# A change to a kernel

A Trainium2 kernel in raw Bass. Each change is traced through the code before it is run; then its result is given, and at the end why.

## The inputs

From the reference program:

~~~python
kernel_name = 'mk_conv_seq_d4_conv_nchw512_r2_d4b286'
~~~

The reference program's inputs, by name, type and shape:

~~~text
x: float32 [1, 256, 32, 32]
L0_conv_w_qkv: float32 [384, 256]
L0_conv_w_proj: float32 [256, 128]
L0_conv_b_proj: float32 [256]
L0_conv_pos_bias: float32 [1, 8, 16, 16]
L0_conv_gamma: float32 [256]
L0_conv_beta: float32 [256]
L1_conv_gn_gamma: float32 [256]
L1_conv_gn_beta: float32 [256]
L1_conv_wq: float32 [256, 256]
L1_conv_bq: float32 [256]
L1_conv_wk: float32 [256, 256]
L1_conv_bk: float32 [256]
L1_conv_wv: float32 [256, 256]
L1_conv_bv: float32 [256]
L1_conv_wo: float32 [256, 256]
L1_conv_bo: float32 [256]
L2_conv_gamma: float32 [256]
L2_conv_beta: float32 [256]
L2_conv_w_qkv: float32 [768, 256]
L2_conv_b_qkv: float32 [768]
L2_conv_w_proj: float32 [256, 256]
L2_conv_b_proj: float32 [256]
L3_conv_Wq: float32 [128, 256]
L3_conv_bq: float32 [128]
L3_conv_Wk: float32 [128, 256]
L3_conv_bk: float32 [128]
L3_conv_Wv: float32 [256, 256]
L3_conv_bv: float32 [256]
L3_conv_Ws: float32 [32, 256]
L3_conv_bs: float32 [32]
L3_conv_We: float32 [32, 256]
L3_conv_be: float32 [32]
~~~

## The kernel

This version passes the check below. Parts that the changes do not touch are left out, as marked.

~~~python
from contextlib import ExitStack
import concourse.bass as bass
from concourse import mybir
F32 = mybir.dt.float32
F32R = mybir.dt.float32r
ALU = mybir.AluOpType
ACT = mybir.ActivationFunctionType
AX = mybir.AxisListType
P = 128
C = 256
KC = C // P
N = 1024
HALF = 512
NH = 8
TILES = N // P
DP = 32
LAYERS = 3
HEAD_DIM = (16, 32, 32)
HEADS_B = 4
BLOCKS = 2 * NH // HEADS_B
UNITS_L = BLOCKS * HEADS_B
STEPS = UNITS_L * TILES
LEAD = 16
A_RING = 4
A_FOUR = (9, 45, 45)
B_RING = 3
PAIRS = TILES // 2
E_SLOTS = 34
SUM_UNITS = 6
SUM_SLOTS = 2 * SUM_UNITS + 4
SLOTS = 5
POS_ROWS = 4
SHIFT_ROW = P - 2
NORM_GROUP = 8
EPS_LN = 1e-5
EPS_GN = (None, 1e5, 1e-5)
# ... lines 37 to 40 left out
RES = 16
W_COLS = (3 * 128 + C, 4 * C, 4 * C)
FOLDED = BLOCKS - 1
REC_STEPS = (66, 94, 117)
PER_ROW = HALF // DP
LEAD_GROWTH = (1, 3, 5, 7)
VALUE_STEPS = ((29, 37, 45, 53), (61, 69, 77, 85), (93, 101, 107, 115))
DEN_STEPS = (49, 81, 111)
OBIAS_STEP = 118
LAST_STEP = 124
OUT_STEPS = (112, 114, 121)
POOL_UNITS = 14
def unit_of(j):
    b, u = j // HEADS_B, j % HEADS_B
    g, f = b // 2, b % 2
    return b, u, g, f, HEADS_B * g + u
def lead_of(s):
    return LEAD + sum(step <= s for step in LEAD_GROWTH)
def maxima_at(s):
    return range(s + lead_of(s - 1) if s > -LEAD else 0, min(s + lead_of(s) + 1, STEPS))
def rows_step(j):
    return TILES * j - (10 if j > 2 else 6)
VALUES_AT = {s: (b, k) for b in range(BLOCKS - 1) for k, s in enumerate(VALUE_STEPS[b])}
ROWS_AT = {rows_step(j): j for j in range(UNITS_L)}
def slot_plan():
    free, done, plan, at = list(range(E_SLOTS)), 0, [], {}
    for s in range(STEPS):
        if not free:
            b, k = done // PAIRS, done % PAIRS
            free += [at[32 * b + 8 * u + t] for u in range(HEADS_B) for t in (2 * k, 2 * k + 1)]
            done += 1
        at[s] = free.pop(0)
        plan.append((at[s], done))
    return plan
def sum_slot(j, k):
    return 2 * (j % SUM_UNITS) + k if k < 2 else 2 * SUM_UNITS + 2 * (j % 2) + k - 2
def attention_chain(nc, x, xt, w0, w1, w2, w3, pos_bias, cols, row0, row3, out):
    ctx = ExitStack()
    with ctx:
        def sb(name, shape, dt=F32):
            return ctx.enter_context(nc.sbuf_tensor(name, shape, dt))
        def sem(name):
            return ctx.enter_context(nc.semaphore(name))
        X = sb("X", [P, KC, N])
        att = sb("att", [P, KC, N])
        XN = att
# ... lines 87 to 90 left out
        q_stack = sb("q_stack", [P, SLOTS, N], F32R)
        k_stack = sb("k_stack", [P, SLOTS, N], F32R)
        V = sb("V", [P, TILES, NH * DP])
        E = sb("E", [P, E_SLOTS, HALF])
        SUMS = sb("SUMS", [P, SUM_SLOTS, HALF])
        ones = sb("ones", [P, P])
# ... lines 97 to 101 left out
        W = [W0, W12, W12]
# ... lines 103 to 107 left out
        ident = sb("ident", [P, P])
        group_avg = sb("group_avg", [P, P])
# ... lines 110 to 130 left out
        posH = SUMS[0:NH, 8:10, :].rearrange("p a n -> p (a n)")
        posL = SUMS[0:NH, 10:12, :].rearrange("p a n -> p (a n)")
        Y = SUMS[:, 8:12, :].rearrange("p a (b c) -> p (a b) c", c=C)
        row0_sb = SUMS[:, 0, 0:C]
        XT = E[:, 0:5, :].rearrange("p a n -> p (a n)")[:, 0:TILES * (C + 1)].rearrange("p (t c) -> p t c", t=TILES)
        OUT = E[:, 8:12, :].rearrange("p (c a) n -> p c (a n)", c=KC)
        QK = V
        QK_prod = SUMS[:, 0:2, :].rearrange("p a (t d) -> p (a t) d", d=P)
        QS = att[:, 0, 0:TILES * L3_DIM].rearrange("p (t d) -> p t d", t=TILES)
# ... lines 140 to 145 left out
        banks = ctx.enter_context(nc.psum_tensor("banks", [P, 8, HALF], F32))
        S, M, PV = banks[:, 0:6, :], banks[:, 6, :], banks[:, 7, :]
        B = banks[:, 0:B_RING, :]
        A = banks[:, B_RING:B_RING + A_RING, :]
        B_PROJ, GAM, BET = [(0, 1), (12, 13), (24, 25)], [(2, 3), (14, 15), (26, 27)], [(4, 5), (16, 17), (28, 29)]
        BQ, BK, BV = [None, (6, 7), (18, 19)], [None, (8, 9), (20, 21)], [None, (10, 11), (22, 23)]
        BE = 30
        x_in, cols_in, w_in, w_v, w_o, pos_dma, row_in, out_dma = (
            [sem(f"x_in{i}") for i in range(2)], sem("cols_in"), [sem(f"w_in{l}") for l in range(4)], sem("w_v"),
            sem("w_o"), sem("pos_dma"), sem("row_in"), sem("out_dma"))
        const_set, ones_set, v_ones, stacks_clear = sem("const_set"), sem("ones_set"), sem("v_ones"), sem("stacks_clear")
        pool_chain, dve_chain = sem("pool_chain"), sem("dve_chain")
        pos_late = [sem(f"pos_late{i}") for i in range(NH - SLOTS)]
        pos_ready, pos_rows, one_rows_in = sem("pos_ready"), sem("pos_rows"), sem("one_rows_in")
        xn_ready = sem("xn_ready")
        proj_done, v_out, high_ready, split_ready = sem("proj_done"), sem("v_out"), sem("high_ready"), sem("split_ready")
        stack_dma = [sem(f"stack_dma{h}") for h in range(NH)]
        half_dma = sem("half_dma")
        second_dma = [sem(f"second_dma{h}") for h in range(HEADS_B)]
        a_done, a_used = sem("a_done"), sem("a_used")
# ... lines 166 to 191 left out
        UNITS = [[("q", 0, 0), ("k", 0, 0), ("k", 0, 1), ("q", 0, 1), ("v", 0, 4), ("v", 4, 4)]]
# ... lines 193 to 197 left out
        V0 = [sum(sum(x[0] == "v" for x in u) for u in UNITS[:l]) for l in range(LAYERS)]
        def qk_count(l, n):
            return QK0[l] + sum(x[0] != "v" for x in UNITS[l][:n + 1])
        def v_count(l, n):
            return V0[l] + sum(x[0] == "v" for x in UNITS[l][:n + 1])
        EARLY = (6, 4, 4)
        LATE_PE = [{}] + 2 * [{-15 + 2 * i: (4 + i // 2, i % 2) for i in range(16)}]
        LATE_ACT = [{}] + 2 * [{5: 8, 9: 9, 13: 10, 17: 11}]
        LATE_DVE = [{}] + 2 * [{7: 8, 11: 9, 15: 10, 19: 11}]
        def proj_bank(n):
            return (B[:, 0, :], B[:, 1, :], PV[:, :], M[:, :])[n] if n < 4 else (PV[:, :], M[:, :])[n % 2]
        def stack_count(l):
            return 16 * 6 * (l + 1)
        def second_count(l):
            return 16 * 3 * (l + 1)
        def half_count(l):
            return 16 * 3 * (l + 1)
        def maxima_tile(i):
            r = i % TILES
            return (r % 4, r // 4) if i < TILES else (r // 2, r % 2)
        def slot_of(h):
            return h % SLOTS
        E_PLAN = slot_plan()
        PAIRS_L = BLOCKS * PAIRS
        POOL_FIRST = (HEADS_B * (BLOCKS - 1), 0, 0)
        DVE_SUMS_L = (UNITS_L - POOL_UNITS) * (TILES - 1)
        def den_groups(l, b, k=1):
            return 2 * BLOCKS * l + 2 * b + k + 1 - 2 * (BLOCKS - 1)
        def dma_count(l, j):
            return 16 * (l * POOL_UNITS // 2 - (l > 0) * POOL_FIRST[0] // 2 + (j - POOL_FIRST[l]) // 2 + 1)
        def sum_count(l, j, k):
            return PAIRS * (l * POOL_UNITS - (l > 0) * POOL_FIRST[0] + j - POOL_FIRST[l]) + k + 1
        def unit_sum_count(l, j, t):
            return DVE_SUMS_L * l + (TILES - 1) * (j - POOL_UNITS) + t
        DENS_IN_RING = (0, BLOCKS - 2, BLOCKS - 2)
        def ring_of_rows(l, j):
            at = rows_step(j)
            return j + max(at, 0) + sum(d < at for d in DEN_STEPS[:DENS_IN_RING[l]])
        def ring_of_scores(l, s):
            return s + sum(rows_step(j) <= s for j in range(UNITS_L)) + sum(d < s for d in DEN_STEPS[:DENS_IN_RING[l]])
        def ring_of_den(l, b):
            return ring_of_scores(l, DEN_STEPS[b]) + 1
        def den_bank(l, b):
            return B[:, ring_of_den(l, b) % B_RING, :] if b < DENS_IN_RING[l] else M
        IN_RING = []
# ... lines 243 to 246 left out
        def maxima_plan(l):
            plan, last = [], {}
            for i in range(STEPS):
                bank = i % 3 if i < A_FOUR[l] else (i - A_FOUR[l] + 3) % A_RING
                plan.append((bank, last.get(bank)))
                last[bank] = i
            return plan
        A_PLAN = [maxima_plan(l) for l in range(LAYERS)]
        PV_OUTS = BLOCKS - 1
        DEN_OUTS = BLOCKS - 1
        def den_count(l, b):
            return DEN_OUTS * (l - 1) + b + 1
        def pv_count(l, b):
            return PV_OUTS * l + b + 1
        p0 = 3 * HEAD_DIM[0]
        OUT_BANK = (3, 5, 4, 0)
        QKS_BANK, XT_BANK = (1, 2), (3, 4)
        KE_BANK = (5, 0)
        FINAL = (1, 2, 3, 4)
        UNIT_ORDER = (0, 2, 1, 3)
        TURNED = (0, 1, 2, 3)
        def token_out(t):
            return S[:, t // 2, C * (t % 2):C * (t % 2 + 1)] if t < TILES // 2 else S[:, t - 2, 0:C]
        def token_pair_out(pair):
            return S[:, pair, :].rearrange("p (t c) -> p t c", c=C) if pair < 2 else S[:, 2 * pair - 2:2 * pair, 0:C]
        QUARTER = HALF // 2
        rec_rows = nc.dram_tensor("rec_rows", (P, PER_ROW), F32, kind="Internal").ap()
        block = ctx.enter_context(nc.Block())
        def head_row(l, h):
            return 16 * h if l == 0 else DP * (h % 4)
        first, second, both = slice(0, HALF), slice(HALF, N), slice(0, N)
        HIGH_Q, LOW_Q = ((0, qH), (1, qH)), ((2, qL),)
        HIGH_K, LOW_K = ((0, kH), (2, kH)), ((1, kL),)
        def load_q(eng, l, h, cs, done, parts=HIGH_Q + LOW_Q):
            p, d, slot = head_row(l, h), HEAD_DIM[l], slot_of(h)
            for blk, src in parts:
                eng.dma_start(q_stack[d * blk:d * (blk + 1), slot, cs].bitcast(F32),
                              src[p:p + d, cs].bitcast(F32)).then_inc(done, 16)
        def load_k(eng, l, h, cs, done, parts=HIGH_K + LOW_K):
            p, d, slot = head_row(l, h), HEAD_DIM[l], slot_of(h)
            for blk, src in parts:
                eng.dma_start(k_stack[d * blk:d * (blk + 1), slot, cs].bitcast(F32),
                              src[p:p + d, cs].bitcast(F32)).then_inc(done, 16)
        @block.sync
        def _(sp):
            sp.dma_start(W0[:, :, 0:2 * P], w0[:, :, 0:2 * P]).then_inc(w_in[0], 16)
            for half in range(2):
                sp.dma_start(X[:, :, HALF * half:HALF * (half + 1)],
                             x[:, :, HALF * half:HALF * (half + 1)].rearrange("c p n -> p c n")).then_inc(x_in[half], 16)
            sp.dma_start(W0[:, :, 2 * P:], w0[:, :, 2 * P:]).then_inc(w_v, 16)
            sp.wait_ge(stacks_clear, 3)
            def shift_rows(l, j):
                m = UNITS_L * l + j
                _, _, _, f, h = unit_of(j)
                sp.wait_ge(rows_out, m + 1)
                sp.dma_start(q_stack[SHIFT_ROW:P, slot_of(h), HALF * f:HALF * (f + 1)].bitcast(F32)
                             .rearrange("r (t c) -> r t c", t=4),
                             mHL[:, m % 2, :].bitcast(F32)).then_inc(shift_dma[m % 2], 16)
            def fold_sums(l, b):
                if l == 0:
                    sp.wait_ge(pv_out, pv_count(l, b))
                    src, row = pv_sb, DP // 2
                else:
                    sp.wait_ge(den_out, den_count(l, b))
                    src, row = den_sb, 0
                sp.dma_start(den_in[:, :], src[row:P:DP, :].rearrange("u (d n) -> u d n", n=PER_ROW)).then_inc(dens_folded, 16)
            def reciprocal_rows(l, b):
                sp.wait_ge(recs_folded, FOLDED * l + b + 1)
                sp.wait_ge(recs_spread, 16 * (FOLDED * l + b))
                sp.dma_start(rec_rows, rec_out[:, :]).then_inc(recs_rows, 16)
            def spread_reciprocals(l, b):
                sp.wait_ge(recs_rows, 16 * (FOLDED * l + b + 1))
                sp.wait_ge(att_ready, FOLDED * l + b)
                sp.wait_ge(att_tail, 2 * l)
                sp.dma_start(rec_sb[:, :],
                             rec_rows.rearrange("(u o d) n -> u o (d n)", u=HEADS_B, o=1)
                             .to_broadcast([HEADS_B, DP, HALF])).then_inc(recs_spread, 16)
            for l in range(LAYERS):
                if l:
                    sp.wait_ge(b_done, STEPS * l)
                sp.wait_ge(high_ready, QK0[l] + 1)
                load_q(sp, l, 0, first, stack_dma[0], HIGH_Q)
                sp.wait_ge(split_ready, QK0[l] + 1)
                load_q(sp, l, 0, first, stack_dma[0], LOW_Q)
                for half, cs, done in ((0, first, stack_dma[0]), (1, second, half_dma)):
                    sp.wait_ge(high_ready, QK0[l] + 2 + half)
                    load_k(sp, l, 0, cs, done, HIGH_K)
                    sp.wait_ge(split_ready, QK0[l] + 2 + half)
                    load_k(sp, l, 0, cs, done, LOW_K)
                for h in (1, 2):
                    load_q(sp, l, h, first, stack_dma[h])
                    load_k(sp, l, h, both, stack_dma[h])
                shift_rows(l, 0)
                load_q(sp, l, 3, first, stack_dma[3])
                load_k(sp, l, 3, both, stack_dma[3])
                sp.wait_ge(split_ready, QK0[l] + 4)
                for h in (0, 1):
# ... lines 344 to 349 left out
                if l == 0:
                    sp.dma_start(W12[:, :, :], w1).then_inc(w_in[1], 16)
                    sp.dma_start(bias3[:, :], row3.to_broadcast([P, L3_COLS])).then_inc(row_in, 16)
                    sp.dma_start(row0_sb, row0.to_broadcast([P, C])).then_inc(xt_in, 16)
                if l == 1:
                    sp.dma_start(W3[:, :, :], w3).then_inc(w_in[3], 16)
# ... lines 356 to 359 left out
                for h in range(4, NH):
                    if h >= SLOTS:
                        shift_rows(l, h + 1)
                        sp.wait_ge(b_done, STEPS * l + 32 + TILES * (h - SLOTS + 1))
                    load_q(sp, l, h, both, stack_dma[h])
                    load_k(sp, l, h, both, stack_dma[h])
# ... lines 366 to 388 left out
                             OUT[:, n // 2, HALF * (n % 2):HALF * (n % 2 + 1)]).then_inc(out_dma, 16)
            sp.wait_ge(out_dma, 64)
        @block.gpsimd
        def _(pool):
            pool.dma_start(pos_in[:, :, :], pos_bias[0]).then_inc(pos_dma, 16)
            pool.memset(ones[:, :], 1.0).then_inc(ones_set, 1)
            pool.memset(k_stack[:, :, :].bitcast(F32), 0.0).then_inc(stacks_clear, 1)
            pool.wait_ge(ones_set, 1)
            pool.wait_ge(stacks_clear, 3)
            for dst, r in ((q_stack, p0), (k_stack, p0 + 2), (k_stack, SHIFT_ROW)):
                pool.dma_start(dst[r:r + 2, :, :].bitcast(F32), ones[0:2 * SLOTS * N // P, :]).then_inc(one_rows_in, 16)
            pool.memset(ident[:, :], 0.0).then_inc(pool_chain, 1)
            pool.memset(V[:, :, :], 1.0).then_inc(v_ones, 1)
            pool.memset(group_avg[:, :], 1.0 / NORM_GROUP).then_inc(pool_chain, 1)
            pool.memset(eps[:, 0:1], EPS_LN).then_inc(const_set, 1)
            pool.memset(eps[:, 1:2], EPS_GN[1]).then_inc(const_set, 1)
            pool.memset(eps[:, 2:3], EPS_GN[2]).then_inc(const_set, 1)
            pool.wait_ge(pool_chain, 2)
            pool.affine_select(out=ident[:, :], in_=ident[:, :], compare_op=ALU.not_equal, fill=1.0, base=0,
                               pattern=[[-1, P]], channel_multiplier=1).then_inc(const_set, 1)
            ga = group_avg[:, :].rearrange("p (g j) -> p g j", j=NORM_GROUP)
            pool.affine_select(out=ga, in_=ga, compare_op=ALU.is_ge, fill=0.0, base=0,
                               pattern=[[-NORM_GROUP, P // NORM_GROUP], [0, NORM_GROUP]],
                               channel_multiplier=1).then_inc(pool_chain, 1)
            pool.wait_ge(pool_chain, 3)
            pool.affine_select(out=ga, in_=ga, compare_op=ALU.is_ge, fill=0.0, base=NORM_GROUP - 1,
                               pattern=[[NORM_GROUP, P // NORM_GROUP], [0, NORM_GROUP]],
                               channel_multiplier=-1).then_inc(const_set, 1)
            for part, src in enumerate((posH, posL)):
                pool.wait_ge(pos_ready, part + 1)
                for dst, r in ((q_stack, p0 + 2 + part), (k_stack, p0 + part)):
                    pool.dma_start(dst[r:r + 1, 0:SLOTS, :].bitcast(F32), src[0:SLOTS, :]).then_inc(pos_rows, 16)
            def load_pos(h):
                pool.wait_ge(b_done, 32 + TILES * (h - SLOTS + 1))
                for part, src in enumerate((posH, posL)):
                    for dst, r in ((q_stack, p0 + 2 + part), (k_stack, p0 + part)):
                        pool.dma_start(dst[r:r + 1, slot_of(h), :].bitcast(F32), src[h:h + 1, :]).then_inc(pos_late[h - SLOTS], 16)
            def normalise(l, b):
                g, f = b // 2, b % 2
                pool.wait_ge(recs_spread, 16 * (FOLDED * l + b + 1))
                pool.wait_ge(pv_out, pv_count(l, b))
                pool.tensor_tensor(att[:, g, HALF * f:HALF * (f + 1)], pv_sb[:, :], rec_sb[:, :],
                                   ALU.mult).then_inc(att_ready, 1)
# ... lines 432 to 463 left out
        def _(act):
            act.dma_start(col[:, :], cols).then_inc(cols_in, 16)
            act.wait_ge(ones_set, 1)
            act.activation(q_stack[:, 2:SLOTS, :],
                           ones[:, 0:1].to_broadcast([P, (SLOTS - 2) * N]).rearrange("p (h n) -> p h n", n=N),
                           ACT.Copy, scale=0.0).then_inc(stacks_clear, 1)
            def project_out(l, n):
                kind, c, half = UNITS[l][n]
                act.wait_ge(proj_done, UNIT0[l] + n + 1)
                src = proj_bank(n)
                if kind == "v":
                    t, tiles = c, half
                    if l == 0:
                        act.activation(V[:, t:t + tiles, :].rearrange("p t (h d) -> p t h d", d=DP)[:, :, :, 0:16],
                                       src.rearrange("p (t h d) -> p t h d", t=tiles, d=16),
                                       ACT.Copy).then_inc(v_out, 1)
                    else:
                        act.activation(V[:, t:t + tiles, :], src.rearrange("p (t d) -> p t d", t=tiles),
                                       ACT.Copy).then_inc(v_out, 1)
                    return
                high = (qH if kind == "q" else kH)[:, HALF * half:HALF * (half + 1)]
                if c:
                    act.wait_ge(half_dma, half_count(l))
                    for h in range(HEADS_B):
                        act.wait_ge(stack_dma[h], stack_count(l))
                        if kind == "q":
                            act.wait_ge(second_dma[h], second_count(l))
                scale = 0.25 if kind == "q" and l == 0 else 1.0
                bias = 0.0
                if l:
                    i = (BQ if kind == "q" else BK)[l][c]
                    bias = col[:, i:i + 1]
                act.activation(high, src, ACT.Identity, bias=bias, scale=scale).then_inc(high_ready, 1)
            def shift_out(l, j):
                m = UNITS_L * l + j
                act.wait_ge(rows_done, m + 1)
                if m >= 2:
                    act.wait_ge(shift_dma[m % 2], 16 * (m // 2))
                act.activation(mHL[:, m % 2, :], B[0:8, ring_of_rows(l, j) % B_RING, 0:P], ACT.Copy).then_inc(rows_out, 1)
            def probabilities(l, s):
                v = STEPS * l + s
                slot, freed = E_PLAN[s]
                if freed:
                    act.wait_ge(pv_done, PAIRS_L * l + freed)
                if freed and l:
                    b, k = (freed - 1) // PAIRS, (freed - 1) % PAIRS
                    act.wait_ge(sum_ready, sum_count(l, HEADS_B * (b + 1) - 1, k))
                act.wait_ge(b_done, v + 1)
                act.activation(E[:, slot, :], B[:, ring_of_scores(l, s) % B_RING, :], ACT.Exp,
                               scale=1.0 if l == 0 else float(HEAD_DIM[l]) ** -0.5).then_inc(e_ready, 1)
            def numerators_out(l, b):
                act.wait_ge(pv_done, PAIRS_L * l + PAIRS * (b + 1))
                act.wait_ge(att_ready, FOLDED * l + b)
                act.activation(pv_sb[:, :], PV[:, :], ACT.Copy).then_inc(pv_out, 1)
            def denominators_out(l, b):
                act.wait_ge(den_done, den_groups(l, b))
                act.wait_ge(dens_folded, 16 * (FOLDED * l + b))
                act.activation(den_sb[:, :], den_bank(l, b), ACT.Copy).then_inc(den_out, 1)
            NUMERATORS_AT = [{57: 0, 89: 1, 118 if l else 113: 2} for l in range(LAYERS)]
            DENOMINATORS_AT = [{}] + 2 * [{DEN_STEPS[0]: 0, DEN_STEPS[1]: 1, 113: 2}]
            for l in range(LAYERS):
                if l == 0:
                    act.wait_ge(cols_in, 16)
                if l == 1:
                    for half in range(2):
                        tiles = slice(TILES // 2 * half, TILES // 2 * (half + 1))
                        act.wait_ge(token_ready, TILES // 2 * (half + 1))
                        act.activation(rstd8[:, 0, tiles], token_mv[:, tiles, 1], ACT.Sqrt, bias=eps[:, 0:1]).then_inc(sd_ready, 1)
                    for i, u in enumerate(UNIT_ORDER):
                        c, cs = u // 2, slice(HALF * (u % 2), HALF * (u % 2 + 1))
                        act.wait_ge(y_turned, i + 1)
                        act.activation(X[:, c, cs], S[:, TURNED[i], :], ACT.Identity, scale=col[:, GAM[0][c]:GAM[0][c] + 1],
                                       bias=col[:, BET[0][c]:BET[0][c] + 1]).then_inc(ln_out, 1)
                if l:
# ... lines 538 to 541 left out
                for n in range(6):
                    if l == 0 and n == 4:
                        act.wait_ge(v_ones, 1)
                    project_out(l, n)
                shift_out(l, 0)
# ... lines 547 to 554 left out
                    if s in NUMERATORS_AT[l]:
                        numerators_out(l, NUMERATORS_AT[l][s])
                    if s in DENOMINATORS_AT[l]:
                        denominators_out(l, DENOMINATORS_AT[l][s])
                if l < 2:
                    if l == 0:
                        act.wait_ge(const_set, 5)
                    else:
                        act.wait_ge(eps_read, 2)
                    act.activation(spare[:, 0:1], eps[:, 0:1], ACT.Sqrt).then_inc(eps_read, 1)
            act.wait_ge(pv_done, PAIRS_L * LAYERS)
            act.wait_ge(sum_ready, sum_count(LAYERS - 1, POOL_UNITS - 1, PAIRS - 1))
            act.wait_ge(unit_sums, DVE_SUMS_L * LAYERS)
            act.activation(XT[:, :, C:C + 1], ones[:, 0:TILES].rearrange("p (t o) -> p t o", o=1), ACT.Copy).then_inc(xt_used, 1)
            for t in range(TILES):
                act.wait_ge(xt_done, t + 1)
                act.activation(XT[:, t, 0:C], S[:, XT_BANK[t % 2], 0:C], ACT.Copy).then_inc(xt_used, 1)
            act.wait_ge(gate_sums, TILES)
            act.activation(gate[:, 1, :], gate[:, 0, :], ACT.Exp, scale=-1.0 / 128).then_inc(gate_exp, 1)
            def key_out(half):
                cs = slice(HALF * half, HALF * (half + 1))
                act.wait_ge(ke_done, half + 1)
                act.activation(Ke[:, cs], S[L3_DIM:2 * L3_DIM, KE_BANK[half], :], ACT.Identity,
                               bias=col[L3_DIM:2 * L3_DIM, BE:BE + 1]).then_inc(ke_used, 1)
                act.activation(ke_stack[:, cs], S[0:L3_STACK, KE_BANK[half], :], ACT.Identity,
                               bias=col[0:L3_STACK, BE:BE + 1]).then_inc(ke_used, 1)
# ... lines 581 to 586 left out
            for u in (1, 3):
                act.wait_ge(vo_done, u + 1)
                act.activation(OUT[:, u // 2, HALF:N], S[:, FINAL[u], :], ACT.Copy).then_inc(fin_act, 1)
        @block.vector
        def _(dve):
            chain = [0]
            def link(ins):
                chain[0] += 1
                ins.then_inc(dve_chain, 1)
                dve.wait_ge(dve_chain, chain[0])
            dve.memset(q_stack[:, 0:2, :].bitcast(F32), 0.0).then_inc(stacks_clear, 1)
            dve.wait_ge(pos_dma, 16)
            pv_rows = pos_v[:, :, :].rearrange("p (y two) x -> p y two x", two=2)
            link(dve.tensor_scalar(pos_t[:, 0:RES, :], pos_in[:, :, :], 0.25, None, ALU.mult))
            link(dve.tensor_scalar(pos_t[:, RES:2 * RES, :], pos_in[:, :, :], 0.75, None, ALU.mult))
            quarter, most = pos_t[:, 0:RES, :], pos_t[:, RES:2 * RES, :]
            link(dve.tensor_tensor(pv_rows[:, 1:RES, 0, :], most[:, 1:RES, :], quarter[:, 0:RES - 1, :], ALU.add))
            link(dve.tensor_tensor(pv_rows[:, 0:RES - 1, 1, :], most[:, 0:RES - 1, :], quarter[:, 1:RES, :], ALU.add))
# ... lines 605 to 613 left out
            link(dve.tensor_copy(pos_x[:, :, RES - 1, 1], pos_v[:, :, RES - 1]))
            dve.tensor_copy(posH.bitcast(F32R), pos).then_inc(pos_ready, 1)
            dve.wait_ge(pos_ready, 1)
            dve.tensor_tensor(posL.bitcast(F32R), pos, posH, ALU.subtract).then_inc(pos_ready, 1)
            dve.wait_ge(cols_in, 16)
            def split(l, n):
                kind, c, half = UNITS[l][n]
                high, low = (qH, qL) if kind == "q" else (kH, kL)
                cs = slice(HALF * half, HALF * (half + 1))
                if l == 0:
                    scalar, op = (0.25 if kind == "q" else 1.0), ALU.mult
                else:
                    i = (BQ if kind == "q" else BK)[l][c]
                    scalar, op = col[:, i:i + 1], ALU.add
                dve.wait_ge(high_ready, qk_count(l, n))
                dve.scalar_tensor_tensor(out=low[:, cs], in0=proj_bank(n), scalar=scalar, in1=high[:, cs].bitcast(F32),
                                         op0=op, op1=ALU.subtract).then_inc(split_ready, 1)
# ... lines 631 to 650 left out
            def folded_reciprocals(l, b):
                n = FOLDED * l + b
                dve.wait_ge(dens_folded, 16 * (n + 1))
                dve.wait_ge(recs_rows, 16 * n)
                dve.reciprocal(rec_out[:, :], den_in[:, :]).then_inc(recs_folded, 1)
            def add_exps(l, j, t):
                slot, first = sum_slot(j, 0), E[:, E_PLAN[TILES * j][0], :]
                dve.wait_ge(e_ready, STEPS * l + TILES * j + t + 1)
                if t > 1:
                    dve.wait_ge(unit_sums, unit_sum_count(l, j, t - 1))
                elif l:
                    dve.wait_ge(den_done, den_groups(l, BLOCKS - 2))
                dve.tensor_tensor(SUMS[:, slot, :], SUMS[:, slot, :] if t > 1 else first, E[:, E_PLAN[TILES * j + t][0], :],
                                  ALU.add).then_inc(unit_sums, 1)
            def obias_of(l):
                dve.wait_ge(vb_done, l)
                dve.tensor_tensor(obias[:, :], M[:, 0:2], col[:, B_PROJ[l][0]:B_PROJ[l][1] + 1],
                                  ALU.add).then_inc(obias_set, 1)
            def last_block(l):
                dve.wait_ge(den_done, den_groups(l, BLOCKS - 1))
                for part in range(2):
                    cs = slice(QUARTER * part, QUARTER * (part + 1))
                    dve.reciprocal(last_rec[:, cs], M[:, cs]).then_inc(rec_ready, 1)
                dve.wait_ge(pv_done, PAIRS_L * (l + 1))
                for part in range(2):
                    cs = slice(QUARTER * part, QUARTER * (part + 1))
                    dve.wait_ge(rec_ready, 2 * l + part + 1)
                    dve.tensor_tensor(att[:, KC - 1, HALF + QUARTER * part:HALF + QUARTER * (part + 1)], PV[:, cs],
                                      last_rec[:, cs], ALU.mult).then_inc(att_tail, 1)
            def group_norm(l):
                g = gsmall
# ... lines 682 to 698 left out
            def unit_stats(u):
                dve.bn_stats(stats[:, u // 2, u % 2, :],
                             X[:, u // 2, HALF * (u % 2):HALF * (u % 2 + 1)]).then_inc(stats_in, 1)
            def residual_sum(l, i):
                u = UNIT_ORDER[i]
                c, cs = u // 2, slice(HALF * (u % 2), HALF * (u % 2 + 1))
                dve.wait_ge(out_done, 4 * l + i + 1)
                dve.scalar_tensor_tensor(out=X[:, c, cs], in0=S[:, OUT_BANK[u], :], scalar=obias[:, c:c + 1],
                                         in1=X[:, c, cs], op0=ALU.add, op1=ALU.add).then_inc(x_ready, 1)
            def token_sums(pair):
                dve.wait_ge(out_done, pair + 1)
                dve.tensor_tensor(Y[:, 2 * pair:2 * pair + 2, :], token_pair_out(pair),
                                  Y[:, 2 * pair:2 * pair + 2, :], ALU.add).then_inc(y_ready, 1)
                dve.wait_ge(y_ready, pair + 1)
                for t in (2 * pair, 2 * pair + 1):
                    dve.bn_stats(token_stats[:, t, :], Y[:, t, :]).then_inc(token_in, 1)
                for t in (2 * pair, 2 * pair + 1):
                    dve.wait_ge(token_in, t + 1)
                    dve.bn_aggr(token_mv[:, t, :], token_stats[:, t, :]).then_inc(token_ready, 1)
            def token_scale(half):
                tiles = slice(TILES // 2 * half, TILES // 2 * (half + 1))
                dve.wait_ge(sd_ready, half + 1)
                dve.reciprocal(rstd8[:, 1, tiles], rstd8[:, 0, tiles]).then_inc(rstd_ready, 1)
                dve.wait_ge(token_ready, TILES // 2 * (half + 1))
                dve.wait_ge(rstd_ready, half + 1)
                for t in range(TILES // 2 * half, TILES // 2 * (half + 1)):
                    dve.tensor_scalar(Y[:, t, :], Y[:, t, :], token_mv[:, t, 0:1], rstd8[:, 1, t:t + 1],
                                      ALU.subtract, ALU.mult).then_inc(y_scaled, 1)
# ... lines 727 to 766 left out
            dve.wait_ge(row_in, 16)
            dve.tensor_reduce(fold[:, :], ident[:, :].rearrange("p (g d) -> p d g", d=L3_DIM), AX.X, ALU.add).then_inc(fold_set, 1)
            for t in range(TILES):
                b = t % 2
# ... lines 771 to 786 left out
            def key_low(half):
                cs = slice(HALF * half, HALF * (half + 1))
                mid = slice(L3_DIM, 2 * L3_DIM)
                dve.wait_ge(ke_used, 2 * (half + 1))
                dve.tensor_tensor(ke_stack[mid, cs], Ke[:, cs], ke_stack[mid, cs].bitcast(F32),
                                  ALU.subtract).then_inc(ke_ready, 1)
# ... lines 793 to 815 left out
        def _(pe):
            def keep_warm(n):
                for _ in range(n):
                    pe.matmul(PV[:, 0:P], ones[:, :], ones[:, :], start=True, stop=True)
            def projection(l, n, chunks=range(2)):
                kind, c, half = UNITS[l][n]
                src = X if l == 0 else XN
                bank = proj_bank(n)
                if n >= 4 and 0 in chunks:
                    if UNITS[l][n - 2][0] == "v":
                        pe.wait_ge(v_out, v_count(l, n - 2))
                    else:
                        pe.wait_ge(split_ready, qk_count(l, n - 2))
                if kind == "v":
                    t, tiles = c, half
                    wide = HALF // tiles
                    for j in range(tiles):
                        if 2 * j // tiles not in chunks:
                            continue
                        for kc in range(KC):
                            mm = pe.matmul(bank[:, wide * j:wide * (j + 1)],
                                           src[:, kc, P * (t + j):P * (t + j + 1)],
                                           W[l][:, kc, 2 * wide:3 * wide], start=(kc == 0), stop=(kc == KC - 1))
                else:
                    wide = P if l == 0 else C
                    off = (0 if kind == "q" else wide) + P * c
                    for kc in chunks:
                        mm = pe.matmul(bank, W[l][:, kc, off:off + P],
                                       src[:, kc, HALF * half:HALF * (half + 1)],
                                       start=(kc == 0), stop=(kc == KC - 1))
                if 1 in chunks:
                    mm.then_inc(proj_done, 1)
            def scores_for_max(l, i):
# ... lines 849 to 851 left out
                if r == 0:
                    pe.wait_ge(stack_dma[h], stack_count(l))
                    if f and g == 0:
                        pe.wait_ge(second_dma[h], second_count(l))
                    if l == 0 and h >= SLOTS:
                        pe.wait_ge(pos_late[h - SLOTS], 16 * POS_ROWS)
                if i == HEADS_B:
                    pe.wait_ge(half_dma, half_count(l))
                bank, reader = A_PLAN[l][i]
                if reader is not None:
                    pe.wait_ge(a_used, STEPS * l + reader + 1)
                if i == A_FOUR[l]:
                    if l == 0:
                        pe.wait_ge(v_out, v_count(l, 5))
                    else:
                        pe.wait_ge(split_ready, qk_count(l, 11))
                t, half = maxima_tile(i)
                q0, k0 = HALF * f + P * t, HALF * half
                pe.matmul(A[:, bank, :], q_stack[0:SHIFT_ROW, slot, q0:q0 + P],
                          k_stack[0:SHIFT_ROW, slot, k0:k0 + HALF], start=True, stop=True).then_inc(a_done, 1)
            def ring_free(l, i):
                if i < B_RING:
                    return
                kind, at = IN_RING[l][i - B_RING]
                if kind == "den":
                    pe.wait_ge(den_out, den_count(l, at))
                elif kind == "rows":
                    pe.wait_ge(rows_out, UNITS_L * l + at + 1)
                else:
                    pe.wait_ge(e_ready, STEPS * l + at + 1)
            def transpose_max(l, j):
                m = UNITS_L * l + j
                pe.wait_ge(max_split, 3 * (m + 1))
                ring_free(l, ring_of_rows(l, j))
                pe.transpose(B[0:8, ring_of_rows(l, j) % B_RING, 0:P], maxHL[:, m % 2, 1:3, :].rearrange("p a t -> p (a t)").bitcast(F32),
                             ident[:, :]).then_inc(rows_done, 1)
            def scores(l, s):
                j, t = s // TILES, s % TILES
                _, _, _, f, h = unit_of(j)
                m, slot = UNITS_L * l + j, slot_of(h)
                if t == 0:
                    pe.wait_ge(shift_dma[m % 2], 16 * (m // 2 + 1))
                ring_free(l, ring_of_scores(l, s))
                pe.matmul(B[:, ring_of_scores(l, s) % B_RING, :], k_stack[:, slot, P * t:P * (t + 1)],
                          q_stack[:, slot, HALF * f:HALF * (f + 1)],
                          start=True, stop=True).then_inc(b_done, 1)
            def values(l, b, t):
                pe.wait_ge(e_ready, STEPS * l + 32 * b + 24 + t + 1)
                if t == 0 and b:
                    pe.wait_ge(pv_out, pv_count(l, b - 1))
                for u in range(HEADS_B):
                    h = HEADS_B * (b // 2) + u
                    mm = pe.matmul(PV[DP * u:DP * (u + 1), :], V[:, t, DP * h:DP * (h + 1)],
                                   E[:, E_PLAN[32 * b + 8 * u + t][0], :], start=(t == 0), stop=(t == TILES - 1))
                if t % 2:
                    mm.then_inc(pv_done, 1)
            def denominators(l, b, k):
                bank, first = den_bank(l, b), HEADS_B * b
                if k == 0 and b < DENS_IN_RING[l]:
                    ring_free(l, ring_of_den(l, b))
                elif k == 0:
                    pe.wait_ge(a_used, STEPS * (l + 1))
                pe.wait_ge(sum_dma[0], dma_count(l, first + 2))
                pe.wait_ge(sum_dma[1], dma_count(l, first + 3))
                for u in range(HEADS_B):
                    mm = pe.matmul(bank[DP * u:DP * (u + 1), :], ones[:, 0:DP], SUMS[:, sum_slot(first + u, k), :],
                                   start=(k == 0), stop=(k == 1))
                mm.then_inc(den_done, 1)
            def last_denominators(l, k):
                first = HEADS_B * (BLOCKS - 1)
                if k == 0:
                    pe.wait_ge(a_used, STEPS * (l + 1))
                    pe.wait_ge(sum_dma[0], dma_count(l, first))
                    pe.wait_ge(sum_dma[1], dma_count(l, first + 1))
                    if l:
                        pe.wait_ge(obias_set, l)
# ... lines 928 to 935 left out
            def project(l, half, kc, c):
                wo = W_COLS[l] - C
                mm = pe.matmul(S[:, OUT_BANK[2 * c + half], :], W[l][:, kc, wo + P * c:wo + P * (c + 1)],
                               att[:, kc, HALF * half:HALF * (half + 1)], start=(kc == 0), stop=(kc == KC - 1))
                if kc == KC - 1:
                    mm.then_inc(out_done, 1)
            def project_ahead(l, i):
                pe.wait_ge(a_used, STEPS * (l + 1))
                pe.wait_ge(att_ready, FOLDED * l + i // 2 + 1)
                if l == 2:
                    pe.wait_ge(w_o, 16)
                project(l, i // 2, 0, i % 2)
            def value_bias(l):
                wo = W_COLS[l] - C
                pe.wait_ge(den_out, den_count(l, BLOCKS - 2))
                if l == 2:
                    pe.wait_ge(w_o, 16)
                for c in range(KC):
                    for k in range(KC):
                        mm = pe.matmul(M[:, c:c + 1], W[l][:, k, wo + P * c:wo + P * (c + 1)],
                                       col[:, BV[l][k]:BV[l][k] + 1], start=(k == 0), stop=(k == KC - 1))
                mm.then_inc(vb_done, 1)
            pe.wait_ge(ones_set, 1)
            keep_warm(18)
            for l in range(LAYERS):
                pe.wait_ge(w_in[l], 16)
                if l == 0:
                    pe.wait_ge(x_in[0], 16)
                else:
                    keep_warm(5 if l == 1 else 14)
                    pe.wait_ge(stat_ready, 3 * l - 1)
                    pe.matmul(M[:, 2:4], group_avg[:, :], mv[:, :, 0], start=True, stop=True).then_inc(stat_done, 1)
                    keep_warm(3)
                    pe.wait_ge(stat_ready, 3 * l)
                    pe.matmul(M[:, 4:6], group_avg[:, :], gsmall[:, 3, :], start=True, stop=True).then_inc(stat_done, 1)
                    keep_warm(6)
                    pe.wait_ge(xn_ready, 4 * (l - 1) + 2)
                for n in range(EARLY[l]):
                    if n == 2:
                        if l:
                            pe.wait_ge(xn_ready, 4 * l)
                        else:
                            pe.wait_ge(x_in[1], 16)
                    if n == 4 and l == 0:
                        pe.wait_ge(w_v, 16)
                    projection(l, n)
                if l == 0:
                    pe.wait_ge(const_set, 5)
                    pe.wait_ge(one_rows_in, 48)
                    pe.wait_ge(pos_rows, 16 * 4)
                for s in range(-LEAD, STEPS):
                    if s in ROWS_AT:
                        transpose_max(l, ROWS_AT[s])
                    for i in maxima_at(s):
# ... lines 990 to 1053 left out
            def keys(half, kc):
                mm = pe.matmul(S[0:L3_STACK, KE_BANK[half], :], W3[:, kc, L3_COLS:L3_COLS + L3_STACK],
                               X[:, kc, HALF * half:HALF * (half + 1)], start=(kc == 0), stop=(kc == KC - 1))
                if kc == KC - 1:
                    mm.then_inc(ke_done, 1)
            def residual(u):
                pe.matmul(S[:, FINAL[u], :], ident[:, :], X[:, u // 2, HALF * (u % 2):HALF * (u % 2 + 1)],
                          start=True, stop=False)
# ... lines 1062 to 1119 left out
def kernel(**inputs):
# ... lines 1121 to 1124 left out
    def chunks(w):
        return np.ascontiguousarray(w.reshape(KC, P, -1).transpose(1, 0, 2))
# ... lines 1127 to 1140 left out
    cols[0:L3_STACK, 30] = np.tile(g["L3_conv_be"], 3)
# ... lines 1142 to 1148 left out
    args = [nc.dram_tensor(n, a.shape, mybir.dt.from_np(a.dtype), kind="ExternalInput").ap() for n, a in arrays.items()]
    out = nc.dram_tensor("out_dram", (KC, P, N), F32, kind="ExternalOutput").ap()
# ... lines 1151 to 1154 left out
~~~

## The check

Each version is built for the chip and then run in the instruction-level simulator with its race detector on. The run must end, and the outputs must be finite and agree with the reference within bounds. A version can fail by a data race, a semaphore race, a deadlock, NaN or inf, wrong values, a read of memory that it has not written, or a refusal by the build. The simulator fills memory that was never written with NaN and refuses most reads of bytes that still belong to an earlier tile.

## Change 1, to the kernel above

~~~diff
--- before.py
+++ after.py
@@ -153,6 +153,7 @@
         x_in, cols_in, w_in, w_v, w_o, pos_dma, row_in, out_dma = (
             [sem(f"x_in{i}") for i in range(2)], sem("cols_in"), [sem(f"w_in{l}") for l in range(4)], sem("w_v"),
             sem("w_o"), sem("pos_dma"), sem("row_in"), sem("out_dma"))
+        ident_set = sem("ident_set")
         const_set, ones_set, v_ones, stacks_clear = sem("const_set"), sem("ones_set"), sem("v_ones"), sem("stacks_clear")
         pool_chain, dve_chain = sem("pool_chain"), sem("dve_chain")
         pos_late = [sem(f"pos_late{i}") for i in range(NH - SLOTS)]
@@ -294,7 +295,7 @@
                 sp.dma_start(X[:, :, HALF * half:HALF * (half + 1)],
                              x[:, :, HALF * half:HALF * (half + 1)].rearrange("c p n -> p c n")).then_inc(x_in[half], 16)
             sp.dma_start(W0[:, :, 2 * P:], w0[:, :, 2 * P:]).then_inc(w_v, 16)
-            sp.wait_ge(stacks_clear, 3)
+            sp.wait_ge(stacks_clear, 4)
             def shift_rows(l, j):
                 m = UNITS_L * l + j
                 _, _, _, f, h = unit_of(j)
@@ -330,7 +331,7 @@
                 load_q(sp, l, 0, first, stack_dma[0], LOW_Q)
                 for half, cs, done in ((0, first, stack_dma[0]), (1, second, half_dma)):
                     sp.wait_ge(high_ready, QK0[l] + 2 + half)
-                    load_k(sp, l, 0, cs, done, HIGH_K)
+                    load_k(sp, l, 0, cs, done, HIGH_K[:1])
                     sp.wait_ge(split_ready, QK0[l] + 2 + half)
                     load_k(sp, l, 0, cs, done, LOW_K)
                 for h in (1, 2):
@@ -392,20 +393,24 @@
         def _(pool):
             pool.dma_start(pos_in[:, :, :], pos_bias[0]).then_inc(pos_dma, 16)
             pool.memset(ones[:, :], 1.0).then_inc(ones_set, 1)
-            pool.memset(k_stack[:, :, :].bitcast(F32), 0.0).then_inc(stacks_clear, 1)
-            pool.wait_ge(ones_set, 1)
-            pool.wait_ge(stacks_clear, 3)
-            for dst, r in ((q_stack, p0), (k_stack, p0 + 2), (k_stack, SHIFT_ROW)):
-                pool.dma_start(dst[r:r + 2, :, :].bitcast(F32), ones[0:2 * SLOTS * N // P, :]).then_inc(one_rows_in, 16)
+            pool.memset(k_stack[:, 0:3, :].bitcast(F32), 0.0).then_inc(stacks_clear, 1)
             pool.memset(ident[:, :], 0.0).then_inc(pool_chain, 1)
-            pool.memset(V[:, :, :], 1.0).then_inc(v_ones, 1)
-            pool.memset(group_avg[:, :], 1.0 / NORM_GROUP).then_inc(pool_chain, 1)
             pool.memset(eps[:, 0:1], EPS_LN).then_inc(const_set, 1)
             pool.memset(eps[:, 1:2], EPS_GN[1]).then_inc(const_set, 1)
             pool.memset(eps[:, 2:3], EPS_GN[2]).then_inc(const_set, 1)
+            pool.wait_ge(pool_chain, 1)
+            pool.affine_select(out=ident[:, :], in_=ident[:, :], compare_op=ALU.not_equal, fill=1.0, base=0,
+                               pattern=[[-1, P]], channel_multiplier=1).then_inc(ident_set, 1)
+            pool.wait_ge(ones_set, 1)
+            pool.wait_ge(stacks_clear, 4)
+            for dst, r in ((q_stack, p0), (k_stack, p0 + 2), (k_stack, SHIFT_ROW)):
+                pool.dma_start(dst[r:r + 2, :, :].bitcast(F32), ones[0:2 * SLOTS * N // P, :]).then_inc(one_rows_in, 16)
+            for part, src in enumerate((posH, posL)):
+                pool.wait_ge(pos_ready, part + 1)
+                for dst, r in ((q_stack, p0 + 2 + part), (k_stack, p0 + part)):
+                    pool.dma_start(dst[r:r + 1, 0:SLOTS, :].bitcast(F32), src[0:SLOTS, :]).then_inc(pos_rows, 16)
+            pool.memset(group_avg[:, :], 1.0 / NORM_GROUP).then_inc(pool_chain, 1)
             pool.wait_ge(pool_chain, 2)
-            pool.affine_select(out=ident[:, :], in_=ident[:, :], compare_op=ALU.not_equal, fill=1.0, base=0,
-                               pattern=[[-1, P]], channel_multiplier=1).then_inc(const_set, 1)
             ga = group_avg[:, :].rearrange("p (g j) -> p g j", j=NORM_GROUP)
             pool.affine_select(out=ga, in_=ga, compare_op=ALU.is_ge, fill=0.0, base=0,
                                pattern=[[-NORM_GROUP, P // NORM_GROUP], [0, NORM_GROUP]],
@@ -414,10 +419,6 @@
             pool.affine_select(out=ga, in_=ga, compare_op=ALU.is_ge, fill=0.0, base=NORM_GROUP - 1,
                                pattern=[[NORM_GROUP, P // NORM_GROUP], [0, NORM_GROUP]],
                                channel_multiplier=-1).then_inc(const_set, 1)
-            for part, src in enumerate((posH, posL)):
-                pool.wait_ge(pos_ready, part + 1)
-                for dst, r in ((q_stack, p0 + 2 + part), (k_stack, p0 + part)):
-                    pool.dma_start(dst[r:r + 1, 0:SLOTS, :].bitcast(F32), src[0:SLOTS, :]).then_inc(pos_rows, 16)
             def load_pos(h):
                 pool.wait_ge(b_done, 32 + TILES * (h - SLOTS + 1))
                 for part, src in enumerate((posH, posL)):
@@ -467,6 +468,9 @@
             act.activation(q_stack[:, 2:SLOTS, :],
                            ones[:, 0:1].to_broadcast([P, (SLOTS - 2) * N]).rearrange("p (h n) -> p h n", n=N),
                            ACT.Copy, scale=0.0).then_inc(stacks_clear, 1)
+            act.activation(k_stack[:, 3:SLOTS, :],
+                           ones[:, 0:1].to_broadcast([P, (SLOTS - 3) * N]).rearrange("p (h n) -> p h n", n=N),
+                           ACT.Copy, scale=0.0).then_inc(stacks_clear, 1)
             def project_out(l, n):
                 kind, c, half = UNITS[l][n]
                 act.wait_ge(proj_done, UNIT0[l] + n + 1)
@@ -494,6 +498,9 @@
                     i = (BQ if kind == "q" else BK)[l][c]
                     bias = col[:, i:i + 1]
                 act.activation(high, src, ACT.Identity, bias=bias, scale=scale).then_inc(high_ready, 1)
+                if kind == "k" and not c:
+                    act.wait_ge(high_ready, qk_count(l, n))
+                    load_k(act, l, 0, second if half else first, half_dma if half else stack_dma[0], HIGH_K[1:])
             def shift_out(l, j):
                 m = UNITS_L * l + j
                 act.wait_ge(rows_done, m + 1)
@@ -558,7 +565,7 @@
                         denominators_out(l, DENOMINATORS_AT[l][s])
                 if l < 2:
                     if l == 0:
-                        act.wait_ge(const_set, 5)
+                        act.wait_ge(const_set, 4)
                     else:
                         act.wait_ge(eps_read, 2)
                     act.activation(spare[:, 0:1], eps[:, 0:1], ACT.Sqrt).then_inc(eps_read, 1)
@@ -595,6 +602,7 @@
                 ins.then_inc(dve_chain, 1)
                 dve.wait_ge(dve_chain, chain[0])
             dve.memset(q_stack[:, 0:2, :].bitcast(F32), 0.0).then_inc(stacks_clear, 1)
+            dve.memset(V[:, :, :], 1.0).then_inc(v_ones, 1)
             dve.wait_ge(pos_dma, 16)
             pv_rows = pos_v[:, :, :].rearrange("p (y two) x -> p y two x", two=2)
             link(dve.tensor_scalar(pos_t[:, 0:RES, :], pos_in[:, :, :], 0.25, None, ALU.mult))
@@ -964,6 +972,7 @@
                 else:
                     keep_warm(5 if l == 1 else 14)
                     pe.wait_ge(stat_ready, 3 * l - 1)
+                    pe.wait_ge(const_set, 4)
                     pe.matmul(M[:, 2:4], group_avg[:, :], mv[:, :, 0], start=True, stop=True).then_inc(stat_done, 1)
                     keep_warm(3)
                     pe.wait_ge(stat_ready, 3 * l)
@@ -980,7 +989,7 @@
                         pe.wait_ge(w_v, 16)
                     projection(l, n)
                 if l == 0:
-                    pe.wait_ge(const_set, 5)
+                    pe.wait_ge(ident_set, 1)
                     pe.wait_ge(one_rows_in, 48)
                     pe.wait_ge(pos_rows, 16 * 4)
                 for s in range(-LEAD, STEPS):
~~~

### Trace

1. The hunks in order.
 - New semaphore `ident_set`.
 - SP waits `stacks_clear` at 4 instead of 3.
 - SP's head 0 K load keeps `HIGH_K[:1]`, block 0 only.
 - Pool clears `k_stack[:, 0:3]` only. The `ident` work moves up, the position-row DMAs move ahead of `group_avg`, and the `V` memset leaves.
 - Pool's old late position-row loop is removed.
 - ACT clears `k_stack[:, 3:SLOTS]`.
 - ACT issues `HIGH_K[1:]` for slot 0 after `high_ready`.
 - ACT waits `const_set` at 4.
 - DVE sets `V` to 1.
 - PE waits `const_set` 4 before the `group_avg` matmul, and `ident_set` 1 in layer 0 instead of `const_set` 5.

2. Does `stacks_clear` reach 4? The increments are Pool `k_stack[:, 0:3]` 1, ACT `q_stack[:, 2:5]` 1, ACT `k_stack[:, 3:5]` 1 and DVE `q_stack[:, 0:2]` 1. The sum is 4, so a wait at 4 needs all of them. Slots 0, 1, 2 and 3, 4 cover the five slots of `k_stack`. Neither SP nor Pool can pass early. The new ACT clear reads `ones` after `act.wait_ge(ones_set, 1)`, and its SBUF output has the form of the existing `q_stack` clear.

3. Constants. `const_set` receives three eps memsets and the last `affine_select`, total 4. ACT's wait at 4 therefore covers eps. PE's new wait at 4 covers the finished `group_avg`. `pool_chain` counts `ident` memset 1, `group_avg` memset 2, first select on `ga` 3. The wait at 1 stands before the later increments are issued, so only the `ident` memset can meet it. `ident_set` then signals the finished identity, which PE awaits before its first printed transpose. The three thresholds agree.

4. Could the reordered Pool queue deadlock? Pool waits `stacks_clear` 4. ACT's shares need `ones_set`, already signalled by Pool; DVE's share needs nothing. Pool then waits `pos_ready` 1 and 2, which DVE produces from `pos_dma`, a DMA Pool issued first. The printed DVE lines on that path wait on `dve_chain` and `pos_ready`, not on Pool's later work. PE's `one_rows_in` 48 and `pos_rows` 64 match three and four DMAs. No cycle shows.

5. `V`. DVE writes 1.0 and increments `v_ones`. ACT at `n == 4` waits `v_ones` 1 before writing the first 16 columns of each head. The remaining columns stay 1.0 for layer 0's denominators. PE reads after `v_out`. The move is ordered by `act.wait_ge(v_ones, 1)`.

6. DMA counts for slot 0. In layer 0 `stack_dma[0]` gets Q 3 DMAs, K high block 0 from SP 1, K high block 2 from ACT 1, K low 1: 6 × 16 = 96 = `stack_count(0)`. `half_dma` gets 1 + 1 + 1 = 3 × 16 = 48 = `half_count(0)`. Waits ask for the full totals, 192 and 96 in layer 1, 288 and 144 in layer 2. No printed wait takes a partial total, so splitting the issue between SP and ACT leaves the thresholds sound.

7. Is `kH` landed before ACT's DMA reads it? At n = 1, `UNITS[0][1] = ("k", 0, 0)`; `qk_count(0, 1)` is 2, because q and k precede. ACT waits `high_ready` 2, which its own activation completes. At n = 2 the wait is 3, for the second half. The source read is ordered.

8. Is the destination free in layers 1 and 2? ACT writes `k_stack[2d:3d, 0, ...]`. With d = 32 that is partitions 64 to 95. The last readers in the previous layer are scores on slot 0. ACT's `probabilities` ran `act.wait_ge(b_done, v + 1)` up to v = STEPS·l − 1, hence `b_done` ≥ STEPS·l, the same threshold SP uses. PE matmuls complete in program order, as the Trainium skill states for TensorE, so earlier maxima matmuls are also done. This reuse closes.

9. Is the destination free in layer 0? With d = 16, `HIGH_K[1:]` is `((2, kH),)`: destination `k_stack[32:48, 0, 0:512]` at n = 1 and `k_stack[32:48, 0, 512:1024]` at n = 2. Another writer of exactly these bytes is Pool's `pool.memset(k_stack[:, 0:3, :].bitcast(F32), 0.0).then_inc(stacks_clear, 1)`. SP's moved load stood behind `sp.wait_ge(stacks_clear, ...)`. ACT's issue point has no such wait: its program from the top is the `col` DMA, `ones_set` 1, two clears, `cols_in` 16, then `project_out`.

10. Could an indirect chain give the order? ACT at n = 1 waits `proj_done` for the second projection. PE before that waits `ones_set` 1, `w_in[0]` 16 and `x_in[0]` 16. `ones_set` comes from the Pool memset before the `k_stack` memset and says nothing of the later one. `w_in[0]` and `x_in[0]` come from SP DMAs issued before SP's `stacks_clear` wait. `projection(0, 0)` and `(0, 1)` have n < 4 and take no bank wait. `cols_in` is ACT's own DMA. `high_ready` is incremented by ACT itself. At n = 2 PE adds `x_in[1]`, again issued by SP before its wait. ACT's printed layer 0 path to n = 1 has only one gap, lines 538 to 541, under `if l:`, which is skipped for l = 0.

11. Could ACT's own clears order it? They write `q_stack` slots 2 to 4 and `k_stack` slots 3 and 4, depending only on `ones_set`. They consume no Pool completion after `ones`. So Pool's memset of slots 0 to 2 and ACT's DMA into slot 0, partitions 32 to 47, stay unordered. In time the memset of 3072 elements per partition probably ends before X has arrived, so values may well come out right, but that is timing and not a semaphore edge.

12. The one-row DMAs write partitions 48, 49 of `q_stack`, 50, 51 of `k_stack` and 126, 127. The position rows in `k_stack` are 48 and 49. None touches 32 to 47. Within `k_stack` slot 0 the ACT DMA conflicts only with the clear. PE's wait on `stack_dma[0]` protects its read, not the two writes against each other.

13. The lines left out in `maxima`, `scores_for_max`, `group_norm`, `last_denominators` and `kernel` cannot add a wait on the ACT queue before n = 1. Counts, constants, `V` and deadlock all closed. The remaining fault is the unordered write pair on `k_stack[32:48, 0, :]`, present on every schedule as a missing edge and met early in layer 0. The forecast is a data race reported there.

Verdict before the run: it fails with a data race (chance of passing: 7 in 100).

### Result

The version failed with a data race.

~~~text
RaceCondition: Single-core race (core 0)
WRITE(k_stack) without proper synchronization with prior op WRITE(k_stack) which is Pool instruction #7, but this WRITE is only synchronized with Pool instructions through #6. The current op is SDMA packets on HWDGE queue of Activation (qActDynamicHW) engines 0,1,2,3,4,5,6,7,8,9,10,11,12,13,14,15 (#1 on engine 0).
Prior Instruction I-475 :  PL Memset out=[dt.float32@k_stack_set:[[5120, 128], [1, 3072]]] mode=Const constant=0  update:S[stacks_clear]++1
Current Instruction I-941 : ACT DMACopy wait:S[high_ready]>=2 out=[dt.float32@k_stack_set+163840:[[5120, 16], [1, 512]]] in=[dt.float32@kH_set:[[1024, 16], [1, 512]]] queue=qActDynamicHW mode=Copy oob_is_err=True cce_op=AluOpType.bypass single_packet=False ant_dge_precooked=False  update:S[stack_dma0]+=16
~~~

## Trying a fix

Steps 9 to 11 found it: I-941, waiting only for `high_ready` at 2, writes `k_stack` over Pool instruction #7, memset I-475, while the order reaches only #6. ACT's issue point must supply the `stacks_clear` edge that SP's supplied; waiting there delays no activation before it.

~~~diff
--- before.py
+++ after.py
@@ -501,4 +501,5 @@
                 if kind == "k" and not c:
                     act.wait_ge(high_ready, qk_count(l, n))
+                    act.wait_ge(stacks_clear, 4)
                     load_k(act, l, 0, second if half else first, half_dma if half else stack_dma[0], HIGH_K[1:])
             def shift_out(l, j):
~~~

At 4 the semaphore holds Pool's, DVE's and both ACT clears, so both halves of the layer 0 load follow the memset. ACT issued its own two clears earlier, and the Pool and DVE clears await nothing from projections, so no cycle arises. Later layers pass the wait at once. DMA counts stay 96 and 48. The remaining risk is a second fault, such as a left-out wait on `const_set` at 5 or a reordered constant. Chance of passing: 88 in 100.

The patched version passed the check.

The run confirms that the wait closes the race and that no second fault showed; the patched version was not run on a chip. The patch cures the fault and keeps ACT's share of the load. The copy, and ACT's work queued behind it, now also wait for DVE's clear of `q_stack`, which this copy does not need. Both layer 0 copies need the order after Pool's clear; the wait at n = 1 gives it to the n = 2 copy too, since that copy stands later in ACT's queue. The wait passes at once from then on. No other printed place needs mending.

## Why change 1 failed

Engines run independently and only semaphores order them, as the Trainium skill's overview states; two writes to the same bytes need such an edge as much as a write and a read do. In the passing kernel SP issued this copy behind `sp.wait_ge(stacks_clear, 3)`, which covered Pool's clear.

On a chip a late memset would zero high K values. ACT's two clears take about 4.3 µs first at the skill's rate, so the memset may usually win; harm is possible, not run.

The trace in hindsight. Steps 9 and 10 decided it: the same bytes, and a walk through every ACT wait that finds no Pool completion beyond `ones`. Both hold. Step 11's "probably ends before X has arrived" is a timing guess that the result does not test. The patched version adds only the missing wait and passes, so the simulator's check finds no fault in the counts, constants, `V` move and lack of deadlock of steps 2 to 8. The trace named no second fault, and none showed.

To carry over. When a DMA moves from one engine's queue to another, list the waits that stood before it on the old queue, including one-time waits on buffer clears passed long before. For each order among them that the DMA needs, check that the new queue has the same wait or gets that order through another chain of waits, as step 8 finds for `b_done`.
